# A change to a kernel

A Trainium2 kernel in raw Bass. Each change is traced through the code before it is run; then its result is given, and at the end why.

## The inputs

The reference program's inputs, by name, type and shape:

~~~text
x: float32 [8, 512, 512]
ctx_1024: float32 [8, 512, 512]
fside_1x16xSxS2_0: float32 [1, 16, 512, 512]
mask_Bx1xSxS2_ik1: int32 [8, 1, 512, 512]
L0_xattn_Wq: float32 [512, 512]
L0_xattn_bq: float32 [512]
L0_xattn_Wk: float32 [512, 512]
L0_xattn_bk: float32 [512]
L0_xattn_Wv: float32 [512, 512]
L0_xattn_bv: float32 [512]
L0_xattn_Wo: float32 [512, 512]
L0_xattn_bo: float32 [512]
L0_ffn_W1: float32 [2048, 512]
L0_ffn_W2: float32 [512, 2048]
L0_ffn_ln_g: float32 [512]
L0_ffn_ln_b: float32 [512]
L0_ffn_router_W: float32 [256, 512]
L0_ffn_router_b: float32 [256]
L0_ffn_raw_U: float32 [256, 512]
L0_ffn_raw_V: float32 [256, 512]
L0_ffn_gamma: float32 [1, 1, 512]
~~~

## The kernel

This version passes the check below. Parts that the changes do not touch are left out, as marked.

~~~python
from contextlib import ExitStack
import concourse.bass as bass
from concourse import mybir
P = 128
F32 = mybir.dt.float32
F32R = mybir.dt.float32r
I32 = mybir.dt.int32
ALU = mybir.AluOpType
ACT = mybir.ActivationFunctionType
AX_X = mybir.AxisListType.X
PASSES = ((0, 0), (0, 1), (1, 0))
B, S, D, H = 8, 512, 512, 16
DK = D // H
NT = S // P
NC = D // P
HG = P // DK
FF = 2048
NF = FF // P
NB = 256
# ... lines 20 to 24 left out
QSCALE = -1.0 / float(DK) ** 0.5
def build(nc, x, ctxT, bias, mask, WqT, bq, WkT, bk, WvT, bv, WoT, bo, W1T, W2T,
          ln_g, ln_b, rWT, rb, rawU, rawV, gamma, out):
    q_d, k_d = (nc.dram_tensor(n, (NC * B, P, S), F32, kind="Internal").ap() for n in ("q_d", "k_d"))
    v_d = nc.dram_tensor("v_d", (NC * B, S, P), F32, kind="Internal").ap()
    pos_d = nc.dram_tensor("pos_d", (B, S, S), F32, kind="Internal").ap()
    att_d = nc.dram_tensor("att_d", (NC * B, P, S), F32, kind="Internal").ap()
    part_d = nc.dram_tensor("part_d", (B, S, D), F32, kind="Internal").ap()
    zh_d, zl_d = (nc.dram_tensor(n, (B, P, NC, S), F32, kind="Internal").ap() for n in ("zh_d", "zl_d"))
    with ExitStack() as top:
        ident = top.enter_context(nc.sbuf_tensor("ident", [P, P], F32))
        ones = top.enter_context(nc.sbuf_tensor("ones", [P, P], F32))
        neg_half = top.enter_context(nc.sbuf_tensor("neg_half", [P, NT], F32))
        project(nc, ident, ones, neg_half, x, ctxT, mask, WqT, bq, WkT, bk, WvT, bv,
                q_d, k_d, v_d, pos_d)
        attend(nc, ident, bias, q_d, k_d, v_d, pos_d, att_d)
        mix(nc, ident, ones, neg_half, x, att_d, WoT, bo, ln_g, ln_b, rWT, rb, rawU, rawV, gamma,
# ... lines 42 to 45 left out
def need(eng, semaphore, count):
    if not isinstance(count, int) or count > 0:
        eng.wait_ge(semaphore, count)
def gate(eng, passed):
    eng.sem_inc(passed, 1)
def behind(g, j, lag, steps, rounds):
    if j - lag >= 0:
        return None if isinstance(g, int) and g == rounds else (g, j - lag)
    return None if isinstance(g, int) and g == 0 else (g - 1, j - lag + steps)
def walk_rounds(eng, step, last, steps, rounds):
    for j in range(steps):
        step(0, j, True)
    with eng.Fori(1, rounds) as g:
        for j in range(steps):
            step(g, j, True)
    for j in range(last):
        step(rounds, j, False)
def project(nc, ident, ones, neg_half, x, ctxT, mask, WqT, bq, WkT, bk, WvT, bv,
# ... lines 64 to 66 left out
    NTB = 3
    with ExitStack() as ctx:
        def sb(name, shape, dt=F32):
            return ctx.enter_context(nc.sbuf_tensor("p_" + name, shape, dt))
        def sem(name):
            return ctx.enter_context(nc.semaphore("p_" + name))
        x_raw = sb("x_raw", [P, NT, D])
        c_raw = sb("c_raw", [P, NC, S])
        m_raw = sb("m_raw", [P, NT, S], I32)
# ... lines 76 to 78 left out
        xT_h, xT_l = sb("xT_h", [P, NC, S], F32R), sb("xT_l", [P, NC, S], F32R)
        cT_h, cT_l = sb("cT_h", [P, NC, S], F32R), sb("cT_l", [P, NC, S], F32R)
        q_s, k_s = sb("q_s", [P, NC, S]), sb("k_s", [P, NC, S])
        v_s = sb("v_s", [P, NT, D])
        pos = sb("pos", [P, NT, S])
# ... lines 84 to 86 left out
        fac_row = sb("fac_row", [P, S])
# ... lines 88 to 93 left out
        ps_t = ctx.enter_context(nc.psum_tensor("p_ps_t", [P, NTB, S], F32))
        ps_j = ctx.enter_context(nc.psum_tensor("p_ps_j", [P, NPB, D], F32))
        ps_f = ctx.enter_context(nc.psum_tensor("p_ps_f", [P, S], F32))
# ... lines 97 to 116 left out
        def walk(eng, body):
            with eng.Fori(0, B - 1) as b:
                body(b, True)
            body(B - 1, False)
        block = ctx.enter_context(nc.Block())
        @block.sync
        def _(sp):
# ... lines 124 to 138 left out
            def body(b, more):
                if more:
# ... lines 141 to 148 left out
                if more:
# ... lines 150 to 160 left out
            sp.dma_start(bv_r[:, :], bv.rearrange("(a n) -> a n", a=1).broadcast_to([P, D])).then_inc(small_in, 16)
# ... lines 162 to 165 left out
            walk(sp, body)
# ... lines 167 to 171 left out
        def _(pool):
            pool.memset(ident[:, :], 0.0).then_inc(consts_zeroed, 1)
# ... lines 174 to 176 left out
            pool.affine_select(out=ident[:, :], in_=ident[:, :], compare_op=ALU.not_equal, fill=1.0, base=0,
                               pattern=[[-1, P]], channel_multiplier=1).then_inc(consts_made, 1)
            pool.wait_ge(consts_made, 3)
            def body(b, more):
# ... lines 181 to 183 left out
            walk(pool, body)
        @block.vector
        def _(dve):
# ... lines 187 to 196 left out
            def body(b, more):
# ... lines 198 to 207 left out
                for t in range(NT):
                    dve.tensor_scalar(xn[:, t, :], x_raw[:, t, :], mv[:, t, 0:1], rstd[:, t:t + 1],
                                      ALU.subtract, ALU.mult).then_inc(xn_done, 1)
                for c in range(NC):
                    dve.wait_ge(xT_high, NC * b + c + 1)
                    dve.tensor_tensor(out=xT_l[:, c, :], in0=ps_t[:, c % NTB, :], in1=xT_h[:, c, :].bitcast(F32),
# ... lines 214 to 216 left out
                dve.tensor_scalar(pos[:, :, :], m_raw[:, :, :], 0.0, MASKED, ALU.is_equal, ALU.mult) \
# ... lines 218 to 221 left out
                dve.tensor_scalar(q_fac[:, :], pos_min[:, :], 0.0, QSCALE, ALU.is_equal, ALU.mult) \
                    .then_inc(fac_done, 1)
                dve.wait_ge(fac_done, b + 1)
                for t in range(NT):
                    dve.tensor_scalar(fac_cols[:, t, :], ones[:, :], q_fac[:, t:t + 1], None, ALU.mult) \
# ... lines 227 to 234 left out
                if more:
                    context_low(b + 1)
                dve.wait_ge(fac_row_done, b + 1)
                for c in range(NC):
# ... lines 239 to 242 left out
                    dve.scalar_tensor_tensor(out=q_s[:, c, :], in0=ps_j[:, n % NPB, :], scalar=bq_c[:, c:c + 1],
                                             in1=fac_row[:, :], op0=ALU.add, op1=ALU.mult) \
# ... lines 245 to 251 left out
            walk(dve, body)
        @block.scalar
        def _(act):
            def weight_high(k):
                n, raw, loaded, _ = staging[k]
                act.wait_ge(loaded, 16)
                act.activation(w_h[n][:, :, :], raw, ACT.Copy).then_inc(w_high, 1)
            def context_high(b):
                act.wait_ge(c_in, 16 * b + 16)
                act.activation(cT_h[:, :, :], c_raw[:, :, :], ACT.Copy).then_inc(cT_high, 1)
            def body(b, more):
                act.wait_ge(k_out, 16 * (b + 1))
                for c in range(NC):
                    n = K_AT + c
                    act.wait_ge(projected, NPJ * b + n + 1)
                    act.activation(k_s[:, c, :], ps_j[:, n % NPB, :], ACT.Identity, bias=bk_c[:, c:c + 1]) \
                        .then_inc(k_done, 1)
                for c in range(NC):
                    act.wait_ge(x_turned, NC * b + c + 1)
                    act.activation(xT_h[:, c, :], ps_t[:, c % NTB, :], ACT.Copy).then_inc(xT_high, 1)
                if more:
# ... lines 273 to 275 left out
                act.activation(fac_row[:, :], ps_f[:, :], ACT.Copy).then_inc(fac_row_done, 1)
            weight_high(0)
            context_high(0)
            weight_high(1)
            weight_high(2)
            act.wait_ge(small_in, 48)
            walk(act, body)
        @block.tensor
        def _(pe):
            pe.wait_ge(consts_made, 3)
            def body(b, more):
                def product(n, pairs):
                    if n < V_AT:
                        pe.wait_ge(bank_free, NVQ * b + n + 1)
                    elif n < Q_AT:
                        pe.wait_ge(k_done, NC * b + n - V_AT + 1)
                    else:
                        pe.wait_ge(bank_free, NPB + NVQ * b + n - Q_AT + 1)
                    for k, (w, m) in enumerate(pairs):
                        last = pe.matmul(ps_j[:, n % NPB, :], w, m, start=k == 0, stop=k == len(pairs) - 1)
                    last.then_inc(projected, 1)
                def features(w, a, c):
                    cs = slice(c * P, (c + 1) * P)
                    return [(w[m][:, k, cs], a[n][:, k, :]) for k in range(NC) for m, n in PASSES]
                pe.wait_ge(w_low, 1)
                pe.wait_ge(cT_low, b + 1)
                for c in range(NC):
                    product(K_AT + c, features((w_h[1], w_l[1]), (cT_h, cT_l), c))
                pe.wait_ge(xn_done, NT * (b + 1))
                for c in range(NC):
                    if c >= NTB:
                        pe.wait_ge(xT_low, NC * b + c - NTB + 1)
                    for t in range(NT):
                        last = pe.transpose(ps_t[:, c % NTB, t * P:(t + 1) * P], xn[:, t, c * P:(c + 1) * P],
                                            ident[:, :])
                    last.then_inc(x_turned, 1)
                pe.wait_ge(w_low, 2)
                for t in range(NT):
                    ts = slice(t * P, (t + 1) * P)
                    product(V_AT + t, [(a[:, k, ts], w[:, k, :]) for k in range(NC)
                                       for a, w in ((cT_h, w_h[2]), (cT_h, w_l[2]), (cT_l, w_h[2]))])
                pe.wait_ge(cols_done, NT * (b + 1))
                for t in range(NT):
                    last = pe.matmul(ps_f[:, t * P:(t + 1) * P], fac_cols[:, t, :], ident[:, :], start=True, stop=True)
                last.then_inc(fac_turned, 1)
                pe.wait_ge(w_low, 3)
                pe.wait_ge(xT_low, NC * (b + 1))
                for c in range(NC):
                    product(Q_AT + c, features((w_h[0], w_l[0]), (xT_h, xT_l), c))
            walk(pe, body)
def attend(nc, ident, bias, q_d, k_d, v_d, pos_d, att_d):
    NG = 4
    GQ = NT
    QR = NG * GQ
    TR = QR * HG
# ... lines 331 to 336 stand in the diff
            return ctx.enter_context(nc.sbuf_tensor("a_" + name, shape, dt))
        def sem(name):
            return ctx.enter_context(nc.semaphore("a_" + name))
        q, k = sb("q", [P, NG, S]), sb("k", [P, NG, S])
        v = sb("v", [P, NG, NT, P])
        pos = sb("pos", [P, NG, NT, S])
        bias_t = sb("bias_t", [P, HG, NT, S])
# ... lines 344 to 357 stand in the diff
        bias_in = [sem(f"bias_in{t}") for t in range(NT)]
        nbm_pool, nbm_dve = sem("nbm_pool"), sem("nbm_dve")
        scored, summed, exped, turned = sem("scored"), sem("summed"), sem("exped"), sem("turned")
        kept_act, kept_dve, weighed = sem("kept_act"), sem("kept_dve"), sem("weighed")
        inverted, rows_turned, rows_kept = sem("inverted"), sem("rows_turned"), sem("rows_kept")
        y_done = sem("y_done")
        y_out = [sem("y_out0"), sem("y_out1")]
# ... lines 365 to 390 stand in the diff
        @block.sync
        def _(sp):
            def load_pos(g, j):
                sp.dma_start(pos[:, j, :, :], tokens(pos_d[g % (B // NG) * NG + j])).then_inc(pos_in[j], 16)
            def load_qk(g, j):
                sp.dma_start(q[:, j, :], q_d[NG * g + j]).then_inc(qk_in[j], 16)
                sp.dma_start(k[:, j, :], k_d[NG * g + j]).then_inc(qk_in[j], 16)
# ... lines 398 to 404 stand in the diff
            sp.sem_inc(y_out[0], 16)
            sp.sem_inc(y_out[1], 16)
            load_pos(0, 0)
            load_qk(0, 0)
            load_v(0, 0)
            sp.wait_ge(bias_in[NT - 1], 16)
            for j in range(1, NG):
                load_pos(0, j)
                load_qk(0, j)
                load_v(0, j)
            def round_of(g, first):
                for j in range(NG):
                    sp.wait_ge(summed, TR * g + HG * GQ * (j + 1))
                    load_pos(g + 1, j)
                    load_qk(g + 1, j)
                    if not (first and j == 0):
                        pg, pj = before(g, j)
                        n = NG * pg + pj
                        sp.wait_ge(weighed, 2 * NT * (n + 1))
                        load_v(pg + 1, pj)
                        store(n, pj)
            round_of(0, True)
            with sp.Fori(1, ROUNDS - 1) as g:
                round_of(g, False)
            sp.wait_ge(weighed, 2 * NT * NG * (ROUNDS - 1))
            load_v(ROUNDS - 1, NG - 1)
            store(NG * (ROUNDS - 1) - 1, NG - 1)
            for j in range(NG):
                store(NG * (ROUNDS - 1) + j, j)
            for n in range(2):
                sp.wait_ge(y_out[n], 16 * (NC * B // 2 + 1))
        @block.gpsimd
        def _(pool):
            def load_bias(hg, qt):
                rows = slice(qt * P, (qt + 1) * P)
                pool.dma_start(bias_t[:, :, qt, :], bias[0, hg * HG:(hg + 1) * HG, rows, :].rearrange("h p n -> p h n")) \
                    .then_inc(bias_in[qt], 16)
            def step(hg, g, j, half):
                b, qt = j // GQ, j % GQ
                if qt == 0:
                    pool.wait_ge(pos_in[b], 16 * g + 16)
                if half == 0 and b == 0:
                    pool.wait_ge(bias_in[qt], 16 * (hg + 1))
                for i in range(HG):
                    if nbm_by_dve(j, i):
                        continue
                    pool.wait_ge(turned, tiles((g, j)) + i + 1)
                    pool.tensor_tensor(out=t_s[:, j % NN, i, :], in0=pos[:, b, qt, :], in1=bias_t[:, i, qt, :],
                                       op=ALU.subtract).then_inc(nbm_pool, 1)
            load_bias(0, 0)
            pool.wait_ge(qk_in[0], 32)
            for qt in range(1, NT):
                load_bias(0, qt)
            halves = B // NG
            for hg in range(NC):
                for half in range(halves):
                    g = hg * halves + half
                    for j in range(QR):
                        step(hg, g, j, half)
                        if hg < NC - 1 and half == halves - 1 and j >= QR - GQ:
                            pool.wait_ge(nbm_pool, count(lambda j, i: not nbm_by_dve(j, i), (g, j), HG - 1))
                            load_bias(hg + 1, j % GQ)
        @block.tensor
        def _(pe):
            pe.sem_inc(turned, NN * HG)
            def step(g, j, more):
                if more:
                    b, qt = j // GQ, j % GQ
                    if qt == 0:
# ... lines 474 to 534 stand in the diff
        @block.vector
        def _(dve):
            def nbm(g, j):
                b, qt, i = j // GQ, j % GQ, HG - 1
                dve.wait_ge(pos_in[b], 16 * g + 16)
                if b == 0:
                    halves = B // NG
                    dve.wait_ge(bias_in[qt], 16 * ((g + halves) // halves))
                dve.wait_ge(turned, tiles((g, j)) + i + 1)
                dve.tensor_tensor(out=t_s[:, j % NN, i, :], in0=pos[:, b, qt, :], in1=bias_t[:, i, qt, :],
                                  op=ALU.subtract).then_inc(nbm_dve, 1)
            def row_min(g, j, i):
                dve.wait_ge(scored, tiles((g, j)) + i + 1)
                if nbm_by_dve(j, i):
                    dve.wait_ge(nbm_dve, count(nbm_by_dve, (g, j), i))
                else:
                    dve.wait_ge(nbm_pool, count(lambda j, i: not nbm_by_dve(j, i), (g, j), i))
                gate(dve, passed)
                dve.tensor_tensor_reduce(t_s[:, j % NN, i, :], ps_s[:, i, :], t_s[:, j % NN, i, :], 1.0, 3.0e38,
                                         ALU.add, ALU.min, nmax[:, j % NN, i:i + 1]).then_inc(summed, 1)
            def keep(at, i):
                dve.wait_ge(turned, HG * NN + tiles(at) + i + 1)
                half_free(dve, at)
                dst, src = keep_tile(at, i)
# ... lines 559 to 585 stand in the diff
        @block.scalar
        def _(act):
            def keep(at, i):
                act.wait_ge(turned, HG * NN + tiles(at) + i + 1)
                half_free(act, at)
# ... lines 591 to 613 stand in the diff
            return ctx.enter_context(nc.sbuf_tensor("m_" + name, shape, dt))
        def sem(name):
            return ctx.enter_context(nc.semaphore("m_" + name))
        att = sb("att", [P, NT, D])
        x_b = sb("x_b", [P, NT, D])
        aT = [sb("aT_h", [P, NC, S], F32R), sb("aT_l", [P, NC, S], F32R)]
        zT = [sb("zT_h", [P, NC, S], F32R), sb("zT_l", [P, NC, S], F32R)]
        hT = [sb("hT_h", [P, NL, S], F32R), sb("hT_l", [P, NL, S], F32R)]
        x1 = sb("x1", [P, 2, NT, D])
        z = sb("z", [P, NT, D])
        wo = [sb("wo_h", [P, NC, D], F32R), sb("wo_l", [P, NC, D], F32R)]
        ru = [sb("ru_h", [P, NC, 2 * NB], F32R), sb("ru_l", [P, NC, 2 * NB], F32R)]
        vg = [sb("vg_h", [P, NL, D], F32R), sb("vg_l", [P, NL, D], F32R)]
        bo_r, gam_r, rb_r, r_row = sb("bo_r", [P, D]), sb("gam_r", [P, D]), sb("rb_r", [P, NB]), sb("r_row", [P, NB])
        g_c, b_c = sb("g_c", [P, NC]), sb("b_c", [P, NC])
        b_cols = sb("b_cols", [P, NC, P])
        g_mean = sb("g_mean", [P, NB])
        rw_f = sb("rw_f", [P, NC, NB])
        rc, hl, sel = sb("rc", [P, NT, NB]), sb("hl", [P, NT, NB]), sb("sel", [P, NT, NB])
        r_abs, u = sb("r_abs", [P, NT, NB]), sb("u", [P, NT, NB])
        w, ln_w = sb("w", [P, NT, NB]), sb("ln_w", [P, NT, NB])
        top = sb("top", [P, NT, 8])
        ssum, tanh_s, coef = sb("ssum", [P, NT]), sb("tanh_s", [P, NT]), sb("coef", [P, NT])
        stats, mv = sb("stats", [P, NT, 6]), sb("mv", [P, NT, 2])
        var_e, rstd, var_z, eps_t = sb("var_e", [P, NT]), sb("rstd", [P, NT]), sb("var_z", [P, NT]), sb("eps_t", [P, NT])
        rs = sb("rs", [P, 2, NT])
        nrm, nrm_s, nrm_r = sb("nrm", [P, 2 * NL]), sb("nrm_s", [P, 2 * NL]), sb("nrm_r", [P, 2 * NL])
        ps_t = ctx.enter_context(nc.psum_tensor("m_ps_t", [P, 2, S], F32))
        ps_o = ctx.enter_context(nc.psum_tensor("m_ps_o", [P, NT, D], F32))
        ps_r = ctx.enter_context(nc.psum_tensor("m_ps_r", [P, 2, 2 * NB], F32))
        rows_in, w_in, lat_in = sem("rows_in"), sem("w_in"), sem("lat_in")
        lat_sq, lat_root, lat_max, lat_inv, lat_unit, lat_gam, lat_turned = (
            sem(n) for n in ("lat_sq", "lat_root", "lat_max", "lat_inv", "lat_unit", "lat_gam", "lat_turned"))
        g_scaled, g_summed, g_mean_done, g_centred = (
            sem(n) for n in ("g_scaled", "g_summed", "g_mean_done", "g_centred"))
        w_high, w_low = sem("w_high"), sem("w_low")
        att_in, x_in, xb_done = sem("att_in"), sem("x_in"), sem("xb_done")
        turned, t_high, t_low = sem("turned"), sem("t_high"), sem("t_low")
        a_high, a_low = sem("a_high"), sem("a_low")
        o_ready, o_read = sem("o_ready"), sem("o_read")
        stats_done, mv_done, var_done, rstd_done, vz_done, z_done = (
            sem(n) for n in ("stats_done", "mv_done", "var_done", "rstd_done", "vz_done", "z_done"))
        eps_made = sem("eps_made")
        r_ready, r_read, hl_read = sem("r_ready"), sem("r_read"), sem("hl_read")
        clip_done, top_done, rep_done, sel_done = (
            sem(n) for n in ("clip_done", "top_done", "rep_done", "sel_done"))
        abs_done, u_done, w_done, ln_done, err_done, rest_done, al_done = (
            sem(n) for n in ("abs_done", "u_done", "w_done", "ln_done", "err_done", "rest_done", "al_done"))
        sum_done, tanh_done, den_done, dinv_done, coef_done, hz_done = (
            sem(n) for n in ("sum_done", "tanh_done", "den_done", "dinv_done", "coef_done", "hz_done"))
        z_out, part_out = sem("z_out"), sem("part_out")
        passed = sem("passed")
        TURNS = NC + NL
        SUMS = 2 * NT
        def turns_of(b, last):
            n = NC + TURNS * b
# ... lines 670 to 673 left out
        def walk(eng, front, body):
            front()
            with eng.Fori(0, B // 2 - 1) as r:
                for p in range(2):
                    body(2 * r + p, p, False)
            body(B - 2, 0, False)
            body(B - 1, 1, True)
        block = ctx.enter_context(nc.Block())
        @block.sync
        def _(sp):
            def row(v, n):
                return v.rearrange("(a n) -> a n", a=1).broadcast_to([P, n])
# ... lines 686 to 723 left out
            walk(sp, front, body)
# ... lines 725 to 727 left out
        def _(pool):
# ... lines 729 to 736 left out
            def roots(b, p):
# ... lines 738 to 741 left out
                pool.tensor_tensor(out=var_z[:, :], in0=rstd[:, :], in1=rstd[:, :], op=ALU.mult).then_inc(vz_done, 1)
                pool.wait_ge(vz_done, 4 * b + 1)
                pool.tensor_tensor(out=var_z[:, :], in0=var_z[:, :], in1=mv[:, :, 1], op=ALU.mult).then_inc(vz_done, 1)
# ... lines 745 to 757 left out
            walk(pool, front, body)
        @block.vector
        def _(dve):
# ... lines 761 to 767 left out
            for c in range(NC):
                dve.tensor_scalar(b_cols[:, c, :], ones[:, :], b_c[:, c:c + 1], None, ALU.mult).then_inc(g_scaled, 1)
            for c in range(NC):
                dve.tensor_scalar(rc[:, c, :], rw_f[:, c, :], g_c[:, c:c + 1], None, ALU.mult).then_inc(g_scaled, 1)
            dve.wait_ge(lat_in, 32)
            for n in range(2 * NL):
                dve.tensor_tensor_reduce(x1[:, 1, n, :], z[:, n, :], z[:, n, :], 1.0, 0.0, ALU.mult, ALU.add,
# ... lines 775 to 780 left out
            for n in range(2 * NL):
                dve.tensor_scalar(x1[:, 0, n, :], z[:, n, :], nrm_r[:, n:n + 1], None, ALU.mult).then_inc(lat_unit, 1)
            dve.wait_ge(lat_unit, 2 * NL)
            for n in range(NL, 2 * NL):
                dve.tensor_tensor(out=x1[:, 1, n, :], in0=x1[:, 0, n, :], in1=gam_r[:, :], op=ALU.mult) \
# ... lines 786 to 789 left out
            dve.tensor_scalar(g_mean[:, :], ps_r[:, 0, 0:NB], 1.0 / D, None, ALU.mult).then_inc(g_mean_done, 1)
            dve.tensor_tensor(out=r_row[:, :], in0=ps_r[:, 1, 0:NB], in1=rb_r[:, :], op=ALU.add) \
# ... lines 792 to 798 left out
            for h in range(2):
                dve.wait_ge(lat_turned, h + 1)
                split(3 + h, ru[0][:, 2 * h:2 * h + 2, NB:2 * NB], ru[1][:, 2 * h:2 * h + 2, NB:2 * NB],
                      ps_t[:, h, :].rearrange("p (c n) -> p c n", n=NB))
            dve.sem_inc(r_read, 2)
            def lows(n, dst, count):
                for c in range(count):
                    dve.wait_ge(t_high, n + c + 1)
                    dve.tensor_tensor(out=dst[1][:, c, :], in0=ps_t[:, c % 2, :], in1=dst[0][:, c, :].bitcast(F32),
                                      op=ALU.subtract).then_inc(t_low, 1)
            def residual(b, p, n, tiles):
                if tiles[0] == 0:
                    need(dve, part_out, 16 * b)
                for t in tiles:
                    dve.wait_ge(xb_done, NT * b + t + 1)
                    dve.wait_ge(o_ready, n + t + 1)
                    dve.tensor_tensor(out=x1[:, p, t, :], in0=ps_o[:, t, :], in1=x_b[:, t, :], op=ALU.add) \
                        .then_inc(o_read, 1)
            def moments(b, p, n):
# ... lines 818 to 820 left out
                need(dve, vz_done, 4 * b)
# ... lines 822 to 827 left out
            def normalise(b, p):
                dve.wait_ge(rstd_done, b + 1)
                for t in range(NT):
                    dve.tensor_scalar(z[:, t, :], x1[:, p, t, :], mv[:, t, 0:1], rstd[:, t:t + 1],
                                      ALU.subtract, ALU.mult).then_inc(z_done, 1)
            def route(b, p):
                dve.wait_ge(vz_done, 4 * b + 4)
                for t in range(NT):
                    dve.wait_ge(r_ready, NT * b + t + 1)
                    dve.scalar_tensor_tensor(out=rc[:, t, :], in0=ps_r[:, t % 2, 0:NB], scalar=rs[:, p, t:t + 1],
                                             in1=r_row[:, :], op0=ALU.mult, op1=ALU.add).then_inc(r_read, 1)
# ... lines 839 to 851 left out
            def weigh(b):
                dve.wait_ge(w_done, b + 1)
                dve.scalar_tensor_tensor(out=w[:, :, :], in0=w[:, :, :], scalar=-1.0, in1=u[:, :, :],
                                         op0=ALU.add, op1=ALU.subtract).then_inc(err_done, 1)
                dve.wait_ge(err_done, b + 1)
                dve.scalar_tensor_tensor(out=w[:, :, :], in0=rc[:, :, :], scalar=0.0, in1=w[:, :, :],
                                         op0=ALU.max, op1=ALU.subtract).then_inc(rest_done, 1)
                dve.wait_ge(rest_done, b + 1)
                dve.wait_ge(ln_done, b + 1)
                dve.tensor_tensor(out=w[:, :, :], in0=w[:, :, :], in1=ln_w[:, :, :], op=ALU.add).then_inc(al_done, 1)
                dve.wait_ge(al_done, b + 1)
                dve.wait_ge(sel_done, b + 1)
                gate(dve, passed)
                for t in range(NT):
                    dve.tensor_tensor_reduce(sel[:, t, :], w[:, t, :], sel[:, t, :], 1.0, 0.0, ALU.mult, ALU.add,
                                             ssum[:, t:t + 1]).then_inc(sum_done, 1)
                dve.wait_ge(sum_done, NT * (b + 1))
                dve.tensor_scalar(coef[:, :], ssum[:, :], UNIT_EPS, None, ALU.add).then_inc(den_done, 1)
                dve.wait_ge(den_done, b + 1)
                dve.reciprocal(coef[:, :], coef[:, :]).then_inc(dinv_done, 1)
                dve.wait_ge(dinv_done, b + 1)
                dve.wait_ge(tanh_done, b + 1)
                dve.tensor_tensor(out=coef[:, :], in0=coef[:, :], in1=tanh_s[:, :], op=ALU.mult).then_inc(coef_done, 1)
                dve.wait_ge(coef_done, b + 1)
                dve.wait_ge(hl_read, 2 + NT * (b + 1))
                for t in range(NT):
                    dve.scalar_tensor_tensor(out=hl[:, t, :], in0=sel[:, t, :], scalar=coef[:, t:t + 1],
                                             in1=hl[:, t, :], op0=ALU.mult, op1=ALU.mult).then_inc(hz_done, 1)
# ... lines 880 to 889 left out
            def body(b, p, last):
# ... lines 891 to 895 left out
                weigh(b)
# ... lines 897 to 904 left out
                for t in range(NT):
                    dve.wait_ge(o_ready, s_lat + t + 1)
                    dve.tensor_tensor(out=x1[:, p, t, :], in0=ps_o[:, t, :], in1=x1[:, p, t, :], op=ALU.add) \
# ... lines 908 to 910 left out
            walk(dve, front, body)
        @block.scalar
        def _(act):
# ... lines 914 to 916 left out
            def highs(n, dst, count):
                for c in range(count):
                    act.wait_ge(turned, n + c + 1)
                    act.activation(dst[0][:, c, :], ps_t[:, c % 2, :], ACT.Copy).then_inc(t_high, 1)
            def att_high(b):
                act.wait_ge(att_in, 16 * (b + 1))
                need(act, o_ready, 2 * NT * b - NT)
                act.activation(aT[0][:, :, :], att[:, :, :], ACT.Copy).then_inc(a_high, 1)
# ... lines 925 to 928 left out
            def body(b, p, last):
# ... lines 930 to 932 left out
                for t in range(NT):
                    act.wait_ge(r_read, 2 + NT * b + t + 1)
                    act.activation(hl[:, t, :], ps_r[:, t % 2, NB:2 * NB], ACT.Copy).then_inc(hl_read, 1)
# ... lines 936 to 940 left out
                act.activation(w[:, :, :], u[:, :, :], ACT.Identity, bias=1.0).then_inc(w_done, 1)
                act.activation(ln_w[:, :, :], u[:, :, :], ACT.Ln, bias=1.0).then_inc(ln_done, 1)
# ... lines 943 to 948 left out
            walk(act, front, body)
        @block.tensor
        def _(pe):
            pe.wait_ge(g_scaled, 2 * NC)
            for c in range(NC):
                last = pe.matmul(ps_r[:, 0, 0:NB], ones[:, :], rc[:, c, :], start=c == 0, stop=c == NC - 1)
            last.then_inc(g_summed, 1)
            for c in range(NC):
                last = pe.matmul(ps_r[:, 1, 0:NB], b_cols[:, c, :], rw_f[:, c, :], start=c == 0, stop=c == NC - 1)
            last.then_inc(g_summed, 1)
            pe.wait_ge(lat_unit, 2 * NL)
            for c in range(NC):
                for n in range(NL):
                    last = pe.transpose(ps_t[:, c // 2, (c % 2 * NL + n) * P:(c % 2 * NL + n + 1) * P],
                                        x1[:, 0, n, c * P:(c + 1) * P], ident[:, :])
# ... lines 964 to 966 left out
            def turn(n, src, count):
                for c in range(count):
                    need(pe, t_low, n + c - 1)
                    for t in range(NT):
                        last = pe.transpose(ps_t[:, c % 2, t * P:(t + 1) * P], src[:, t, c * P:(c + 1) * P],
                                            ident[:, :])
                    last.then_inc(turned, 1)
# ... lines 974 to 978 left out
            def project_out(n):
                for t in range(NT):
                    need(pe, o_read, n + t - NT + 1)
                    sums(ps_o[:, t, :], aT, wo, t, NC).then_inc(o_ready, 1)
            def front():
# ... lines 984 to 986 left out
                turn(0, z, NC)
            def body(b, p, last):
# ... lines 989 to 991 left out
                for t in range(NT):
                    pe.wait_ge(r_read, NT * b + t + 1)
                    pe.wait_ge(hl_read, NT * b + t + 1)
                    sums(ps_r[:, t % 2, :], zT, ru, t, NC).then_inc(r_ready, 1)
# ... lines 996 to 999 left out
                turn(t_lat, hl, NL)
                pe.wait_ge(t_low, t_lat + NL)
                for t in range(NT):
                    pe.wait_ge(o_read, s_lat + t - NT + 1)
                    sums(ps_o[:, t, :], hT, vg, t, NL).then_inc(o_ready, 1)
                if not last:
                    pe.wait_ge(z_done, NT * (b + 2))
                    turn(t_z, z, NC)
            walk(pe, front, body)
def feed(nc, W1T, W2T, zh_d, zl_d, part_d, out):
    LAG = 2
    NG = 4
    STEPS = 2 * NF
    ROUNDS = B // 2
    with ExitStack() as ctx:
        def sb(name, shape, dt=F32):
            return ctx.enter_context(nc.sbuf_tensor("f_" + name, shape, dt))
        def sem(name):
            return ctx.enter_context(nc.semaphore("f_" + name))
        w1 = [sb("w1_h", [P, NC, FF], F32R), sb("w1_l", [P, NC, FF], F32R)]
        w2 = [sb("w2_h", [P, NF, D], F32R), sb("w2_l", [P, NF, D], F32R)]
        zT = [sb("zT_h", [P, 2, NC, S], F32R), sb("zT_l", [P, 2, NC, S], F32R)]
        part = sb("part", [P, NT, D])
        y = sb("y", [P, NT, D])
        g_f = sb("g_f", [P, NG, S])
        g_h, g_l = sb("g_h", [P, NG, S], F32R), sb("g_l", [P, NG, S], F32R)
        ps_h = ctx.enter_context(nc.psum_tensor("f_ps_h", [P, NG, S], F32))
        ps_y = ctx.enter_context(nc.psum_tensor("f_ps_y", [P, NT, D], F32))
# ... lines 1028 to 1033 left out
        y_done, y_out = sem("y_done"), sem("y_out")
        NQ = 4
        NPC = 2 * NF // NQ
        stages = [part, y]
        def source(n):
            rows = slice(n // 2 * NQ * P, (n // 2 + 1) * NQ * P)
            return tokens(W1T[:, rows] if n % 2 == 0 else W2T[rows, :])
# ... lines 1041 to 1050 left out
        block = ctx.enter_context(nc.Block())
        @block.sync
        def _(sp):
# ... lines 1054 to 1058 left out
            def store(b):
                sp.wait_ge(y_done, NT * (b + 1))
                sp.dma_start(tokens(out[b]), y[:, :, :]).then_inc(y_out, 16)
            for n in range(NPC):
                need(sp, w_low, n - 1)
# ... lines 1064 to 1067 left out
            sp.sem_inc(y_out, 16)
            load_part(0)
            with sp.Fori(0, ROUNDS - 1) as g:
# ... lines 1071 to 1078 left out
            sp.wait_ge(y_out, 16 * (B + 1))
# ... lines 1080 to 1088 left out
        def _(act):
            act.sem_inc(gelu_done, NG)
            def step(g, j, more):
                for n in pieces_before(g, j):
                    act.wait_ge(stage_in[n % 2], 16 * (n // 2 + 1))
                    act.activation(placed(n, 0), stages[n % 2][:, :, :], ACT.Copy).then_inc(w_high, 1)
# ... lines 1095 to 1098 left out
            walk_rounds(act, step, 0, STEPS, ROUNDS)
        @block.vector
        def _(dve):
            def step(g, j, more):
# ... lines 1103 to 1106 left out
                if more:
                    n = STEPS * g + j
                    dve.wait_ge(gelu_done, NG + n + 1)
                    need(dve, g_used, n - NG + 1)
                    dve.tensor_copy(g_h[:, j % NG, :], g_f[:, j % NG, :]).then_inc(g_high, 1)
                if (at := behind(g, j, LAG + 1, STEPS, ROUNDS)) and at[1] % NF == NF - 1:
                    b = 2 * at[0] + at[1] // NF
                    dve.wait_ge(part_in, 16 * b + 16)
                    dve.wait_ge(y_out, 16 * b + 16)
                    dve.wait_ge(g_used, STEPS * at[0] + at[1] + 1)
                    for t in range(NT):
                        dve.tensor_tensor(out=y[:, t, :], in0=ps_y[:, t, :], in1=part[:, t, :], op=ALU.add) \
                            .then_inc(y_done, 1)
            walk_rounds(dve, step, LAG + 1, STEPS, ROUNDS)
        @block.tensor
        def _(pe):
            def step(g, j, more):
                if more:
# ... lines 1125 to 1135 left out
                if at := behind(g, j, LAG, STEPS, ROUNDS):
# ... lines 1137 to 1141 left out
                    for t in range(NT):
                        if f == 0:
                            need(pe, y_done, NT * (b - 1) + t + 1)
# ... lines 1145 to 1149 left out
            walk_rounds(pe, step, LAG, STEPS, ROUNDS)
INPUTS = ("x", "ctxT", "bias", "mask", "WqT", "bq", "WkT", "bk", "WvT", "bv", "WoT", "bo", "W1T", "W2T",
          "ln_g", "ln_b", "rWT", "rb", "rawU", "rawV", "gamma")
def kernel(x, ctx_1024, fside_1x16xSxS2_0, mask_Bx1xSxS2_ik1, L0_xattn_Wq, L0_xattn_bq, L0_xattn_Wk, L0_xattn_bk,
# ... lines 1154 to 1158 left out
    given = {
        "x": x, "ctxT": np.asarray(ctx_1024).transpose(0, 2, 1), "bias": fside_1x16xSxS2_0,
# ... lines 1161 to 1174 left out
    out = nc.dram_tensor("out_x", (B, S, D), F32, kind="ExternalOutput").ap()
# ... lines 1176 to 1178 left out
~~~

## The check

Each version is built for the chip and then run in the instruction-level simulator with its race detector on. The run must end, and the outputs must be finite and agree with the reference within bounds. A version can fail by a data race, a semaphore race, a deadlock, NaN or inf, wrong values, a read of memory that it has not written, or a refusal by the build. The simulator fills memory that was never written with NaN and refuses most reads of bytes that still belong to an earlier tile.

## Change 1, to the kernel above

~~~diff
--- before.py
+++ after.py
@@ -331,6 +331,7 @@
     ROUNDS = NC * B // NG
     NN = 4
     HALF = S // 2
+    BANK = (0, 1, 0, 2)
     DVE_NBM = (1, GQ + 1, 2 * GQ + 1)
     with ExitStack() as ctx:
         def sb(name, shape, dt=F32):
@@ -344,14 +345,13 @@
         t_s = sb("t_s", [P, NN, HG, S])
         nmax = sb("nmax", [P, NN, HG])
         pT = sb("pT", [P, 2, HG, NT, HALF])
-        total = sb("total", [P, 2, NT, HG])
-        rinv = sb("rinv", [P, 2, NT, HG])
-        r_rows = sb("r_rows", [P, 2, S])
+        total = sb("total", [P, 2, 2, HG])
+        rinv = sb("rinv", [P, 2, 2, HG])
+        r_rows = sb("r_rows", [P, 2, HALF])
         y = sb("y", [P, 2, S])
         ps_s = ctx.enter_context(nc.psum_tensor("a_ps_s", [P, HG, S], F32))
-        ps_t = ctx.enter_context(nc.psum_tensor("a_ps_t", [P, 2, S], F32))
-        ps_o = ctx.enter_context(nc.psum_tensor("a_ps_o", [P, S], F32))
-        ps_r = ctx.enter_context(nc.psum_tensor("a_ps_r", [P, S], F32))
+        ps_t = ctx.enter_context(nc.psum_tensor("a_ps_t", [P, 3, S], F32))
+        ps_o = ctx.enter_context(nc.psum_tensor("a_ps_o", [P, HALF], F32))
         qk_in = [sem(f"qk_in{n}") for n in range(NG)]
         v_in = [sem(f"v_in{n}") for n in range(NG)]
         pos_in = [sem(f"pos_in{n}") for n in range(NG)]
@@ -365,26 +365,23 @@
         passed = sem("passed")
         def lagged(g, j, lag):
             return behind(g, j, lag, QR, ROUNDS)
-        def group_end(g, j, lag):
+        def half_end(g, j, lag):
             at = lagged(g, j, lag)
-            return at if at and at[1] % GQ == GQ - 1 else None
+            return at if at and at[1] % 2 == 1 else None
         def group(at):
             return NG * at[0] + at[1] // GQ
         def walk(eng, step, last):
             walk_rounds(eng, step, last, QR, ROUNDS)
-        def kept_by_dve(j, i):
-            return i % 2 == 1
+        def quad(at):
+            return QR * at[0] + at[1]
+        def half(at):
+            return QR // 2 * at[0] + at[1] // 2
         def nbm_by_dve(j, i):
             return i == HG - 1 and j in DVE_NBM
         def count(owns, at, i):
             own = sum(owns(jj, ii) for jj in range(QR) for ii in range(HG))
             here = sum(owns(jj, ii) for jj in range(at[1] + 1) for ii in range(HG if jj < at[1] else i + 1))
             return own * at[0] + here
-        def wait_kept(eng, at, i):
-            if kept_by_dve(at[1], i):
-                eng.wait_ge(kept_dve, count(kept_by_dve, at, i))
-            else:
-                eng.wait_ge(kept_act, count(lambda j, i: not kept_by_dve(j, i), at, i))
         def tiles(at):
             return HG * (QR * at[0] + at[1])
         block = ctx.enter_context(nc.Block())
@@ -398,7 +395,7 @@
             def load_v(g, j):
                 sp.dma_start(v[:, j, :, :], tokens(v_d[NG * g + j])).then_inc(v_in[j], 16)
             def store(n, j):
-                sp.wait_ge(y_done, n + 1)
+                sp.wait_ge(y_done, 2 * n + 2)
                 sp.dma_start(att_d[n], y[:, j % 2, :]).then_inc(y_out[j % 2], 16)
             def before(g, j):
                 return (g, j - 1) if j else (g - 1, NG - 1)
@@ -474,61 +471,66 @@
                         pe.wait_ge(qk_in[b], 32 * g + 32)
                     if at := lagged(g, j, 1):
                         pe.wait_ge(summed, tiles(at) + HG)
+                    if at := half_end(g, j, 3):
+                        pe.wait_ge(rows_kept, half(at) + 1)
                     for i in range(HG):
                         rows = slice(i * DK, (i + 1) * DK)
                         pe.matmul(ps_s[:, i, :], q[rows, b, qt * P:(qt + 1) * P], k[rows, b, :],
                                   start=True, stop=True).then_inc(scored, 1)
-                def turn(at, heads):
-                    for i in heads:
-                        if i >= 2:
-                            wait_kept(pe, at, i - 2)
-                        elif freed := lagged(g, j, 2):
-                            wait_kept(pe, freed, i + 2)
-                        pe.wait_ge(exped, tiles(at) + i + 1)
-                        for kt in range(NT):
-                            last = pe.transpose(ps_t[:, i % 2, kt * P:(kt + 1) * P],
-                                                t_s[:, at[1] % NN, i, kt * P:(kt + 1) * P], ident[:, :])
-                        last.then_inc(turned, 1)
-                def weigh(kt):
-                    lag = 2 + kt // 2
-                    at = lagged(g, j, lag)
-                    if not at or at[1] % 2 == 0:
-                        return
+                def turn(at, i):
+                    if i == 0:
+                        need(pe, kept_act, 2 * quad(at))
+                    elif i == 2:
+                        pe.wait_ge(kept_act, 2 * quad(at) + 1)
+                    else:
+                        need(pe, kept_dve, 2 * quad(at) - 2 + (i + 1) // 2)
+                    pe.wait_ge(exped, tiles(at) + i + 1)
+                    for kt in range(NT):
+                        last = pe.transpose(ps_t[:, BANK[i], kt * P:(kt + 1) * P],
+                                            t_s[:, at[1] % NN, i, kt * P:(kt + 1) * P], ident[:, :])
+                    last.then_inc(turned, 1)
+                def weigh(at, kt):
                     b, h = at[1] // GQ, at[1] % GQ // 2
                     if kt == 0:
                         if h == 0:
                             pe.wait_ge(v_in[b], 16 * at[0] + 16)
-                            need(pe, y_done, group(at))
-                        pe.wait_ge(kept_dve, count(kept_by_dve, at, HG - 1))
-                        pe.wait_ge(kept_act, count(lambda j, i: not kept_by_dve(j, i), at, HG - 1))
+                        need(pe, y_done, half(at))
+                        pe.wait_ge(kept_dve, 2 * quad(at) + 2)
+                        pe.wait_ge(kept_act, 2 * quad(at) + 2)
                     for i in range(HG):
                         rows = slice(i * DK, (i + 1) * DK)
-                        last = pe.matmul(ps_o[rows, h * HALF:(h + 1) * HALF], v[:, b, kt, rows],
+                        last = pe.matmul(ps_o[rows, :], v[:, b, kt, rows],
                                          pT[:, h, i, kt, :], start=kt == 0, stop=kt == NT - 1)
                     last.then_inc(weighed, 1)
-                if at := lagged(g, j, 1):
-                    turn(at, (0, 1))
-                weigh(0)
-                weigh(2)
-                if at := lagged(g, j, 1):
-                    turn(at, (2, 3))
-                weigh(1)
-                weigh(3)
-                if at := group_end(g, j, 2):
-                    n = group(at)
-                    pe.wait_ge(inverted, n + 1)
-                    need(pe, rows_kept, n)
-                    for qt in range(NT):
+                def spread(at):
+                    pe.wait_ge(inverted, half(at) + 1)
+                    pe.wait_ge(summed, tiles((g, j)) + 1)
+                    for n in range(2):
                         for i in range(HG):
-                            last = pe.matmul(ps_r[i * DK:(i + 1) * DK, qt * P:(qt + 1) * P],
-                                             rinv[:, at[1] // GQ % 2, qt, i:i + 1].broadcast_to([P, DK]),
+                            last = pe.matmul(ps_s[i * DK:(i + 1) * DK, 0, n * P:(n + 1) * P],
+                                             rinv[:, at[1] // 2 % 2, n, i:i + 1].broadcast_to([P, DK]),
                                              ident[:, :], start=True, stop=True)
                     last.then_inc(rows_turned, 1)
+                at = lagged(g, j, 1)
+                if at:
+                    turn(at, 0)
+                    turn(at, 1)
+                if ended := half_end(g, j, 2):
+                    spread(ended)
+                if at:
+                    turn(at, 2)
+                    turn(at, 3)
+                if at := half_end(g, j, 2):
+                    weigh(at, 0)
+                    weigh(at, 1)
+                if at := half_end(g, j, 3):
+                    weigh(at, 2)
+                    weigh(at, 3)
             walk(pe, step, 3)
         def keep_tile(at, i):
             j = at[1]
             return (pT[:, j % GQ // 2, i, :, j % 2 * P:(j % 2 + 1) * P],
-                    ps_t[:, i % 2, :].rearrange("p (k n) -> p k n", k=NT))
+                    ps_t[:, BANK[i], :].rearrange("p (k n) -> p k n", k=NT))
         def half_free(eng, at):
             if at[1] % 2 == 0:
                 need(eng, weighed, 2 * NT * group(at) + NT * (at[1] % GQ // 2) - NT)
@@ -559,27 +561,23 @@
                 dve.tensor_copy(dst, src).then_inc(kept_dve, 1)
             def step(g, j, more):
                 if more:
-                    row_min(g, j, 0)
-                    row_min(g, j, 1)
+                    for i in range(HG):
+                        row_min(g, j, i)
                 if at := lagged(g, j, 1):
                     keep(at, 1)
-                if more:
-                    row_min(g, j, 2)
-                    row_min(g, j, 3)
-                if at := lagged(g, j, 1):
                     keep(at, 3)
-                if at := group_end(g, j, 1):
+                if at := half_end(g, j, 1):
+                    p = at[1] // 2 % 2
                     dve.wait_ge(exped, tiles(at) + HG)
-                    need(dve, rows_turned, group(at) - 1)
-                    p = at[1] // GQ % 2
+                    need(dve, rows_turned, half(at) - 1)
                     dve.reciprocal(rinv[:, p, :, :], total[:, p, :, :]).then_inc(inverted, 1)
-                if at := group_end(g, j, 3):
-                    p, n = at[1] // GQ % 2, group(at)
-                    dve.wait_ge(weighed, 2 * NT * (n + 1))
-                    dve.wait_ge(rows_kept, n + 1)
-                    dve.wait_ge(y_out[p], 16 * (NG // 2 * at[0] + at[1] // GQ // 2) + 16)
-                    dve.tensor_tensor(out=y[:, p, :], in0=ps_o[:, :], in1=r_rows[:, p, :], op=ALU.mult) \
-                        .then_inc(y_done, 1)
+                if at := half_end(g, j, 3):
+                    p, h = at[1] // GQ % 2, at[1] % GQ // 2
+                    dve.wait_ge(weighed, NT * (half(at) + 1))
+                    if h == 0:
+                        dve.wait_ge(y_out[p], 16 * (NG // 2 * at[0] + at[1] // GQ // 2) + 16)
+                    dve.tensor_tensor(out=y[:, p, h * HALF:(h + 1) * HALF], in0=ps_o[:, :], in1=r_rows[:, at[1] // 2 % 2, :],
+                                      op=ALU.mult).then_inc(y_done, 1)
                 if more and j + 1 in DVE_NBM:
                     nbm(g, j + 1)
             walk(dve, step, 3)
@@ -591,23 +589,25 @@
                 dst, src = keep_tile(at, i)
                 act.activation(dst, src, ACT.Copy).then_inc(kept_act, 1)
             def step(g, j, more):
+                at = lagged(g, j, 1)
+                if at:
+                    keep(at, 0)
                 for i in range(HG):
+                    if i == 2 and at:
+                        keep(at, 2)
                     if more:
-                        b, qt = j // GQ, j % GQ
                         act.wait_ge(summed, tiles((g, j)) + i + 1)
-                        if qt == 0 and i == 0:
-                            need(act, inverted, group((g, j)) - 1)
+                        if j % 2 == 0 and i == 0:
+                            need(act, inverted, half((g, j)) - 1)
                         act.activation(t_s[:, j % NN, i, :], t_s[:, j % NN, i, :], ACT.Exp, scale=-1.0,
-                                       bias=nmax[:, j % NN, i:i + 1], accum_out=total[:, b % 2, qt, i:i + 1]) \
+                                       bias=nmax[:, j % NN, i:i + 1], accum_out=total[:, j // 2 % 2, j % 2, i:i + 1]) \
                             .then_inc(exped, 1)
-                    if (at := lagged(g, j, 1)) and i % 2 == 0:
-                        keep(at, i)
-                    if i == 1 and (at := group_end(g, j, 3)):
-                        p, n = at[1] // GQ % 2, group(at)
-                        act.wait_ge(rows_turned, n + 1)
-                        need(act, y_done, n - 1)
-                        act.activation(r_rows[:, p, :], ps_r[:, :], ACT.Copy).then_inc(rows_kept, 1)
-            walk(act, step, 3)
+                    if i == 0 and (ended := half_end(g, j, 2)):
+                        act.wait_ge(rows_turned, half(ended) + 1)
+                        need(act, y_done, half(ended) - 1)
+                        act.activation(r_rows[:, ended[1] // 2 % 2, :], ps_s[:, 0, 0:HALF], ACT.Copy) \
+                            .then_inc(rows_kept, 1)
+            walk(act, step, 2)
 def mix(nc, ident, ones, neg_half, x, att_d, WoT, bo, ln_g, ln_b, rWT, rb, rawU, rawV, gamma, part_d, zh_d, zl_d):
     with ExitStack() as ctx:
         def sb(name, shape, dt=F32):
~~~

### Trace

1. Inventory, in diff order.
- Constants: `BANK = (0, 1, 0, 2)` maps heads to ps_t banks.
- Allocation: `total` and `rinv` become [P,2,2,HG], `r_rows` [P,2,HALF], `ps_t` 3 banks, `ps_o` [P,HALF]; `ps_r` is removed.
- Helpers: `half_end`, `quad` and `half` replace `group_end`, `kept_by_dve` and `wait_kept`.
- sync: the store waits `y_done >= 2n+2`.
- tensor: a `rows_kept` wait before the scores; `turn` per head; `weigh(at, kt)`; `spread` writes the reciprocal rows into `ps_s[:, 0, 0:256]` after `inverted` and `summed`.
- vector: four row_min first, then keep 1 and 3, a reciprocal per half, and y per half.
- scalar: keep 0 first and keep 2 before exp 2; the rows copy moves to lag 2 and reads ps_s; `walk(..., 2)`.

2. Constants: HG = NT = GQ = NG = 4, QR = 16, TR = 64, ROUNDS = 4·8/4 = 8. `walk_rounds` runs g = 0, then g = 1..7, with more=True, and then `step(8, j, False)` for j below `last`.

3. Space. PSUM: ps_s is 8 KiB, ps_t 6 KiB and ps_o 1 KiB, making 15 of 16 KiB per partition, with ps_o at the start of bank 7. No matmul output exceeds one bank: scores take 512 columns, ps_o 256. SBUF shrinks.

4. ps_t banks. Heads 0 and 2 share bank 0, both kept by ScalarE. With q the quad, turn 0 waits `kept_act >= 2q`, so both ScalarE copies of quad q-1 are finished. Turn 2 waits `2q+1`, so head 0 of q is copied. Turn 1 waits `kept_dve >= 2q-1` (head 1 of q-1), and turn 3 waits `2q` (head 3 of q-1). For q = 0 the needs are 0, -1 and 0, so they are skipped. At q = 5 the values are 10, 11, 9 and 10. Every reuse is covered, and no two engines meet in one bank.

5. pT slots. `half_free` needs `8*group + 4*h - 4`, which is 4(H-1) for half H, meaning halves 0..H-2 weighed. Slot h was last used by H-2. `weigh(at, 0)` waits `kept_dve` and `kept_act >= 2*quad + 2` at the odd quad, so all copies of the half have landed.

6. ps_o. The first product of half H needs `y_done >= H`, meaning half H-1 has been read. `y` for H waits `weighed >= 4(H+1)`. `start` is set only at kt 0, and the heads write separate 32-partition quadrants, so kt 2 and 3 one step later accumulate onto their own sums.

7. total, rinv, r_rows. Exp of half H needs `inverted >= H-1`, so total's H-2 slot has been consumed. The reciprocal needs `rows_turned >= H-1`, so rinv's H-2 has been consumed. The rows copy needs `y_done >= H-1`, so r_rows' H-2 has been consumed. The first-trip counts are nonpositive and skipped. The reciprocal waits `exped >= tiles(at)+4`, so all eight totals of the half are written.

8. ps_s bank 0 sharing, mid loop. At step (1,3), `half_end(1,3,2)` is (1,1), so `spread` runs. It waits `summed >= 4·19+1 = 77`, which is row_min(1,3,0), the last reader of bank 0. Row_min 1..3 then read banks 1..3, which are other banks. ScalarE copies after `rows_turned`; the scores of (1,4) wait `rows_kept >= half((1,1))+1`, because `half_end(1,4,3)` is also (1,1). Scores cannot overwrite the rows, and rows cannot overwrite unread scores.

9. The removed VectorE wait `rows_kept >= n+1`. Is r_rows read before it is written? In rounds 0..7, `weigh(at, 2)` and `weigh(at, 3)` at the even step follow the scores' `rows_kept` wait on the same queue, and `y` waits for `weighed`. The order is therefore carried through TensorE. In the tail the `rows_kept` wait sits under `if more:` and is skipped at (8,2), so `y` for the last half has no path from the ScalarE copy through that line. That is a possible race, provided execution gets there.

10. Wait cycles in the steady state. TensorE at step j needs `summed` of j-1, then `exped` of j-1. ScalarE's keep 0 needs turn 0; its exp needs `summed` of j. VectorE runs the row_min of j straight after the scores of j. `spread` at odd j needs the reciprocal, which VectorE issued at step j-1. ScalarE's rows copy stands after exp 0 and needs `spread`, which follows turns 0 and 1 only; turn 2 follows and needs keep 0, already done. No cycle appears.

11. The tail, g = 8, more False, TensorE with j = 0, 1, 2.
- j = 0: `lagged(8,0,1)` gives (7,15), so the turns run. `lagged(8,0,2)` gives (7,14), an even quad, so no spread. `half_end(8,0,3)` gives (7,13), so weigh 2 and 3 run.
- j = 1: `lagged(8,1,1)` has j-lag = 0 and g == rounds, so it is None. `half_end(8,1,2)` has j-lag = -1 and returns (7,15), odd, so `spread((7,15))` is called.
- Inside it, `pe.wait_ge(summed, tiles((g, j)) + 1)` evaluates to 4·(16·8+1)+1 = 517.

12. Who can raise `summed` to 517? Its only increment in `attend` is at the end of `row_min`, `.then_inc(summed, 1)`, called four times per step under `if more:`. That is 8·16·4 = 512. The other uses, in sync, tensor and scalar, are waits. There is no seed like `pe.sem_inc(turned, NN * HG)`; the first scores wait, `tiles((0,0)) + HG` = 4 at step 1, fits a count from zero. So 512 < 517, and the wait can never be met.

13. Could this call be skipped? `spread` has no `more` guard, and `walk(pe, step, 3)` includes j = 1. TensorE stops there: `rows_turned` misses its last increment, so ScalarE waits in its rows copy at (8,1). The last weigh never issues, so VectorE's `y` at (8,2) and sync's final store also wait for ever. The race candidate of step 9 is not reached, since `weighed` stays short.

14. Anything refused or raced earlier? `rinv[..., i:i+1].broadcast_to([P, DK])` is the same operand form as before, and fp32 into ps_s is legal. The store count `2n+2` covers both halves of y. `y_out` is awaited only at h = 0, and h = 1 follows on the same queue with the store not yet issued.

15. Weighing. Rounds 0 to 7 are ordered by the printed waits. The drain step (8,1) asks for `summed` 517 where 512 is the total, on every schedule. The forecast is a hang at the end of the attention phase.

Verdict before the run: it deadlocks (chance of passing: 3 in 100).

### Result

The version deadlocked.

~~~text
DeadlockException: Deadlock detected!
simulate(): machine quiescent with 38 timeline(s) still parked — deadlock:
  The program has branches, so an instruction said to be still to come may never run.
  Core 0: PE is stuck at I-3882 (Matmult, kernel.py:510): a_summed (Sem154) is 512 and must be >= 517. Everything found on this core that adds to it has run; DVE I-10718 (ISA, kernel.py:555) is th
~~~

## Trying a fix

Steps 11 and 12 found this: PE is stuck on `a_summed` at 512, needing 517, from `spread`'s `tiles((g, j)) + 1` at (8,1). The message is cut in its DVE clause. The drain needs the last real quad's count, 512. Step 9's `rows_kept` wait under `if more:` is the same slip, mended too.

~~~diff
--- before.py
+++ after.py
@@ -466,4 +466,6 @@
             pe.sem_inc(turned, NN * HG)
             def step(g, j, more):
+                if at := half_end(g, j, 3):
+                    pe.wait_ge(rows_kept, half(at) + 1)
                 if more:
                     b, qt = j // GQ, j % GQ
@@ -472,6 +474,4 @@
                     if at := lagged(g, j, 1):
                         pe.wait_ge(summed, tiles(at) + HG)
-                    if at := half_end(g, j, 3):
-                        pe.wait_ge(rows_kept, half(at) + 1)
                     for i in range(HG):
                         rows = slice(i * DK, (i + 1) * DK)
@@ -505,5 +505,5 @@
                 def spread(at):
                     pe.wait_ge(inverted, half(at) + 1)
-                    pe.wait_ge(summed, tiles((g, j)) + 1)
+                    pe.wait_ge(summed, tiles((g, j)) + 1 if more else tiles(at) + HG)
                     for n in range(2):
                         for i in range(HG):
~~~

At (8,1) `spread` now waits for 4·127+4 = 512, which is reached. The `rows_kept` wait gives 63 at (8,0), before bank 0 is rewritten, and 64 at (8,2), before the last two products, so `weighed` carries the ScalarE copy to the last `y`. ScalarE reaches 64 at (8,1) after `spread`, so no cycle forms. The remaining risk is a race in the steady rounds or in `mix` that the hang hid. Chance of passing: 86 in 100.

The patched version passed the check.

The run confirms that the hang is gone and that no race or wrong value shows; the patched version was not run on a chip. The patch cures the fault and keeps the shared bank. In the drain, the last two products at (8,2) now also follow a rows copy. The count 512 in `spread` is safe but more than the drain needs: the last reader of the scores in bank 0, row_min(7,15,0), brings `summed` to 509, and the `inverted` wait ahead of it already follows all 512. Nor are the two slips the same: the wait in `spread` stood in the drain with a count out of reach, while the `rows_kept` wait was missing from the drain. The moved `rows_kept` wait was not tested alone; a wait on it in VectorE before `y` would serve the last half too.

## Why change 1 failed

The rule is that a wait above the total of all increments is never met; the arithmetic comes from the code. Before the change the reciprocal rows went to their own `ps_r`, so the drain needed no `summed` wait, and VectorE waited on `rows_kept` itself before `y`. The Trainium skill's page on debugging hangs lists unsatisfiable semaphore waits as a cause, so a chip would hang too (not run).

The trace in hindsight. Steps 11 and 12 decided it, and both hold: the message and the passing run agree with them.

Step 9's second fault, the last half's `y` reading `r_rows` with no wait on the ScalarE copy at (8,1), was never seen in a run, because the failing version stops first. The code supports it: at (8,2) the `rows_kept` wait under `if more:` is skipped. The patched version takes that wait at (8,2) too, ahead of the last two products, so `weighed` carries the order to `y`. No step rested on left-out lines.

To carry over. When a change puts a wait on the current step's count into a software-pipelined step that also runs in drain steps, evaluate it at each drain step and compare it with the total of all increments. Check likewise that waits moved under `if more:` still cover the last lagged reader.
